# A change to a kernel

A Trainium2 kernel in raw Bass. Each change is traced through the code before it is run; then its result is given, and at the end why.

## The inputs

From the reference program:

~~~python
kernel_name = 'mk_conv_preact_d2_conv_nchw256_r4_df77d2'
~~~

The reference program's inputs, by name, type and shape:

~~~text
x: float32 [8, 64, 16, 16]
L0_conv_in_proj_w: float32 [324, 64]
L0_conv_conv_w: float32 [128, 4]
L0_conv_conv_b: float32 [128]
L0_conv_dt_bias: float32 [4]
L0_conv_A_log: float32 [4]
L0_conv_D: float32 [4]
L0_conv_norm_w: float32 [64]
L0_conv_out_proj_w: float32 [64, 128]
L0_conv_se_w1: float32 [16, 64]
L0_conv_se_b1: float32 [16]
L0_conv_se_w2: float32 [64, 16]
L0_conv_se_b2: float32 [64]
L1_conv_bn1_g: float32 [64]
L1_conv_bn1_b: float32 [64]
L1_conv_bn1_m: float32 [64]
L1_conv_bn1_v: float32 [64]
L1_conv_conv1_w: float32 [64, 64, 3, 3]
L1_conv_bn2_g: float32 [64]
L1_conv_bn2_b: float32 [64]
L1_conv_bn2_m: float32 [64]
L1_conv_bn2_v: float32 [64]
L1_conv_conv2_w: float32 [64, 64, 3, 3]
L1_conv_threshold: float32 [1]
~~~

## The kernel

This version passes the check below. Parts that the changes do not touch are left out, as marked.

~~~python
from contextlib import ExitStack
import numpy as np
import concourse.bass as bass
from concourse import mybir
ALU = mybir.AluOpType
ACT = mybir.ActivationFunctionType
AX = mybir.AxisListType
F32 = mybir.dt.float32
BF16 = mybir.dt.bfloat16
P = 128
BATCH, CH, SIDE = 8, 64, 16
TOK = SIDE * SIDE
HALF_B = BATCH // 2
COLS = HALF_B * TOK
BANK = 512
HEADS, HDIM, NST, TAPS = 4, 16, 32, 4
CHUNK = 64
TILES = BATCH * TOK // P
IH = TILES * HEADS
# ... lines 20 to 22 left out
GRP = 16
GROUPS = IH // GRP
SELK = 2 * PARTS * GRP
# ... lines 26 to 36 left out
V_TH = 27
V_DTB, V_ALOG = 28, 32
V_PAIR = 36
V_N = 36 + P
K_ID, K_HALF, K_ROW, K_DELTA, K_SEL = 0, 128, 320, 384, 448
K_N = 480
L_1, L_2, L_3, L_N = 0, 64, 96, 128
A_XS, A_B, A_C, A_Z, A_DT = 0, 64, 96, 128, 192
A_TAP = 128
A_N = 208
B_Z0, B_X0, B_O1, B_O2, B_F1, B_F2 = 0, 64, 128, 192, 256, 288
B_N = 416
UP = TAPS - 1 + TOK
def build(nc, x, wa, cw, wb, vec, cst, c1n, c1t, c2t, out):
    with ExitStack() as ctx:
        def sb(name, shape, dt=F32):
            return ctx.enter_context(nc.sbuf_tensor(name, shape, dt))
        def sem(name):
            return ctx.enter_context(nc.semaphore(name))
        x_sb = sb("x_sb", [P, HALF_B, TOK])
        wa_sb = sb("wa_sb", [P, A_N])
        wb_sb = sb("wb_sb", [P, B_N])
        vc = sb("vc", [P, V_N])
# ... lines 60 to 63 left out
        ident = cs[:, K_ID:K_ID + P]
        pair = vc[:, V_PAIR:V_PAIR + P]
        half_ones = cs[:, K_HALF:K_HALF + P]
        one_row = cs[0:1, K_HALF:K_HALF + CH]
# ... lines 68 to 78 left out
        xc = sb("xc", [P, HALF_B, TOK])
        bc = sb("bc", [P, 2, TOK])
        csilu = sb("csilu", [P, 2, TOK])
        dtx = sb("dtx", [P, IH])
        dta = sb("dta", [P, IH])
        dtb = sb("dtb", [P, IH])
        dtz = sb("dtz", [P, IH])
        dtp = sb("dtp", [P, IH])
        dt = sb("dt", [P, IH])
        aexp = sb("aexp", [P, HEADS])
        dam = sb("dam", [P, P])
        rem = sb("rem", [P, IH])
        damp = sb("damp", [P, GROUPS, 2, PARTS, GRP], BF16)
        rsel = sb("rsel", [P, CHUNK], BF16)
        sel = sb("sel", [SELK, GRP, P], BF16)
        rows3 = sb("rows3", [SELK, GROUPS, CHUNK], BF16)
        onesq = sb("onesq", [P, P])
        upto = sb("upto", [P, P])
# ... lines 97 to 104 stand in the diff
        mm = sb("mm", [P, TILES, HEADS, CHUNK])
        bt = sb("bt", [P, 4, 4, NST])
        xdz = sb("xdz", [P, TILES, HEADS, 2, HDIM])
        x2a = sb("x2a", [CH, TILES, HEADS, HDIM])
        x2b = sb("x2b", [P, 2, 4, 2, CH])
        hc = sb("hc", [P, 3, 2, CH])
        zbf = sb("zbf", [P, BANK], BF16)
        sz = sb("sz", [P, COLS])
        sg0 = sb("sg0", [P, COLS])
        g0 = sb("g0", [P, COLS])
        lxb = sb("lxb", [P, COLS])
        dtw = sb("dtw", [P, IH, HDIM])
# ... lines 117 to 151 left out
        wk2 = sb("wk2", [P, 9, CH], BF16)
        wsum = sb("wsum", [P, 4])
        wjunk = sb("wjunk", [P, W33])
        wmv = sb("wmv", [P, 2, 2])
        aw = sb("aw", [P, 2])
        mxs = sb("mxs", [1, CH])
        mxr = sb("mxr", [1, 1])
        sc = sb("sc", [P, 64])
# ... lines 160 to 166 stand in the diff
        ld_x0, ld_x1, ld_wa, ld_cw, ld_vec, ld_cst, ld_wb = (
            sem(n) for n in ("ld_x0", "ld_x1", "ld_wa", "ld_cw", "ld_vec", "ld_cst", "ld_wb"))
        ld_w1n, ld_w1t, ld_w2t = (sem(n) for n in ("ld_w1n", "ld_w1t", "ld_w2t"))
        st_out = sem("st_out")
        dve_step, pool_step = sem("dve_step"), sem("pool_step")
        zero_bf, zero_dam, zero_xdz, zero_conv, zero_eps, masks_ready = (
            sem(n) for n in ("zero_bf", "zero_dam", "zero_xdz", "zero_conv", "zero_eps", "masks_ready"))
        sel_ready, delta_ready = sem("sel_ready"), sem("delta_ready")
        mv_ready, msq_ready, gm_ready, var_ready, rstd_ready, nbias_ready, u_dve, u_act = (
            sem(n) for n in ("mv_ready", "msq_ready", "gm_ready", "var_ready", "rstd_ready", "nbias_ready", "u_dve", "u_act"))
        ones_ready, cw_ready, tap_ready, zero_u = (sem(n) for n in ("ones_ready", "cw_ready", "tap_ready", "zero_u"))
        xs_proj, b_proj, c_proj, dt_proj, z_proj, z0_proj, x0_proj = (
            sem(n) for n in ("xs_proj", "b_proj", "c_proj", "dt_proj", "z_proj", "z0_proj", "x0_proj"))
# ... lines 180 to 187 stand in the diff
        dt_wide, prefix_sums, lxb_ready, yd_zero, yd_ready, ydx_ready = (
            sem(n) for n in ("dt_wide", "prefix_sums", "lxb_ready", "yd_zero", "yd_ready", "ydx_ready"))
        xt_ready, bt_ready, bt_sb, xd_ready, x2_ready = (
            sem(n) for n in ("xt_ready", "bt_ready", "bt_sb", "xd_ready", "x2_ready"))
        s_ready, h_ready, yi_ready, ya_ready = (sem(n) for n in ("s_ready", "h_ready", "yi_ready", "ya_ready"))
        yg_ready, ysq_ready, ssq_ready, r0_ready, rr_ready, rr_wide, yn_ready, o_ready = (
            sem(n) for n in ("yg_ready", "ysq_ready", "ssq_ready", "r0_ready", "rr_ready", "rr_wide", "yn_ready", "o_ready"))
        osum_ready, osq_ready, oxs_ready, mom_ready = (
            sem(n) for n in ("osum_ready", "osq_ready", "oxs_ready", "mom_ready"))
        s4_ready, f1_ready, f1_sb, f2_ready, sg_ready, x1_ready = (
            sem(n) for n in ("s4_ready", "f1_ready", "f1_sb", "f2_ready", "sg_ready", "x1_ready"))
        onep_ready, res_ready, relu1, h1_ready, conv1, relu2, h2_ready, conv2, o_done = (
            sem(n) for n in ("onep_ready", "res_ready", "relu1", "h1_ready", "conv1", "relu2", "h2_ready", "conv2", "o_done"))
        a4_ready, aw_ready, mxr_ready, norm_ready, hard_ready, w_mm, w_copy, w_pool, w_act = (sem(n) for n in ("a4_ready", "aw_ready", "mxr_ready", "norm_ready", "hard_ready", "w_mm", "w_copy", "w_pool", "w_act"))
        std_ready, w_norm, w_int, wq_ready, bn_ready, norm_w_ready, abs_sum, act_sum, w_stats, bn1_ready = (
            sem(n) for n in ("std_ready", "w_norm", "w_int", "wq_ready", "bn_ready", "norm_w_ready", "abs_sum", "act_sum", "w_stats", "bn1_ready"))
# ... lines 204 to 207 left out
        def wide(ap, n):
            return ap.unsqueeze(2).broadcast_to([ap.shape[0], ap.shape[1], n])
        @block.sync
        def _(sp):
            sp.dma_start(x_sb[:, 0:2, :], x[:, 0:2, :]).then_inc(ld_x0, 16)
            sp.dma_start(vc[:, :], vec).then_inc(ld_vec, 16)
            sp.dma_start(wa_sb[:, :], wa).then_inc(ld_wa, 16)
# ... lines 215 to 223 left out
        def _(pe):
            mul = nc.tensor.matmul
            def pair_stats(bank, col, turn):
# ... lines 227 to 230 left out
                mul(o[:, :, 1], pair, msq[:, :], start=False, stop=True).then_inc(gm_ready, 1)
# ... lines 232 to 245 left out
            for j in range(2):
                for b in range(2):
# ... lines 248 to 251 left out
                    for k in range(2):
                        col = HEADS * tile(j, b, k)
                        at = TAPS - 1 + P * k
                        last = mul(ps[:, DTB, col:col + 8], u[:, 2 * j + b, at:at + P], wa_sb[:, A_DT + 8 * j:A_DT + 8 * j + 8],
# ... lines 256 to 262 left out
            def state_projection(at, bank_col):
                for k in range(TAPS):
                    for h, j, p in halves:
                        for b in range(2):
                            q = 32 * (2 * p + b)
                            last = mul(ps[q:q + 32, BC[j], bank_col:bank_col + TOK], wtap[half(h), k, at:at + 32],
# ... lines 269 to 271 left out
            def x_projection(k):
                for h, j, p in halves:
                    last = mul(ps[half(p), XS[j], :], wtap[half(h), k, A_XS:A_XS + CH], u[half(h), 2 * j:2 * j + 2, k:k + TOK],
# ... lines 275 to 282 left out
            mul(ps[:, STAT, 0:1], pair, aw[:, 0:1], start=True, stop=True).then_inc(w_mm, 1)
# ... lines 284 to 291 left out
            mul(pairs[:, 0], after2[:, :], by_k[:, :, 0, :], start=True, stop=True)
            mul(pairs[:, 1], after2[:, :], by_k[:, :, 0, :], start=True, stop=False)
            mul(pairs[:, 1], half_ones[:, 0:1].broadcast_to([P, P]), by_k[:, :, 1, :], start=False, stop=True).then_inc(sums_ready, 1)
            def prefix(j, *ts):
                for t in ts:
                    at = HEADS * (8 * j + 2 * t)
                    last = mul(ps[:, LXB[j], P * t:P * t + P], dtw[:, at:at + 8, :].rearrange("p i d -> p (i d)"), upto[:, :],
                               start=True, stop=True)
                return last
            pe.wait_ge(dt_wide, 1)
            prefix(0, 0, 1, 2, 3).then_inc(prefix_sums, 1)
            prefix(1, 0, 1)
            pe.wait_ge(lx_ready, 1)
            pe.wait_ge(parts_ready, 2)
            pe.wait_ge(sel_ready, 2)
            for g in range(GROUPS):
                last = mul(ps[0:SELK, DTB, 256 + CHUNK * g:256 + CHUNK * g + CHUNK],
# ... lines 309 to 314 stand in the diff
                j, i4 = divmod(g, 4)
                o = ps[:, SPREAD[g % 2], :].rearrange("p (b h t) -> p b h t", b=2, t=CHUNK)
                for head in range(HEADS):
                    last = mul(o[:, :, head, :], sel[:, HEADS * i4 + head, :], rows3[:, 2 * j:2 * j + 2, :], start=True, stop=True)
                last.then_inc(spread, 1)
            def inner_products(p, b):
                s = slice(64 * p + 32 * b, 64 * p + 32 * b + 32)
                for j in range(2):
                    for c in range(4):
                        k, c2 = divmod(c, 2)
                        t = slice(CHUNK * c, CHUNK * c + CHUNK)
                        col = CHUNK * (4 * j + 2 * k + p)
                        last = mul(ps[half(c2), GB[b], col:col + CHUNK], bc[s, j, t], csilu[s, j, t],
# ... lines 328 to 338 stand in the diff
                    last = mul(ps[half(p), bank[j], :], at[half(h), :], u[half(h), 2 * j:2 * j + 2, TAPS - 1:UP], start=True, stop=True,
                               tile_position=(CH * h, CH * p))
                last.then_inc(done, 1)
            pe.wait_ge(rows_sb, 1)
            spread_rows(0)
            spread_rows(1)
            pe.wait_ge(lxb_ready, 2)
            x_projection(0)
            spread_rows(2)
            x_projection(1)
            spread_rows(3)
# ... lines 350 to 393 stand in the diff
                    o = ps[32 * q:32 * q + 32, HB, :].rearrange("p (c j e) -> p c j e", j=2, e=CH)[:, :, j, :]
                    for c in (0, 2):
                        k = c // 2
# ... lines 397 to 402 stand in the diff
                    for k in range(2):
                        for e in range(2):
                            for p in range(2):
                                for pr in range(2):
                                    q0 = 64 * p + 32 * pr
                                    i, head = tile(j, b, k, p), 2 * pr + e
                                    col = CHUNK * (2 * b + k)
# ... lines 410 to 417 stand in the diff
                for p in range(2):
                    for b in range(2):
                        q = 2 * p + b
                        s = slice(32 * q, 32 * q + 32)
                        for c in range(1, 4):
                            col = CHUNK * (4 * j + c)
                            last = mul(ps[half(p), YI[b], col:col + CHUNK], hc[s, c - 1, j, :],
                                       csilu[s, j, CHUNK * c:CHUNK * c + CHUNK], start=True, stop=True, tile_position=(32 * q, 64 * p))
                last.then_inc(yi_ready, 1)
            def gated_share(j):
                for b in range(2):
                    for p in range(2):
                        h = p ^ j
                        at = BANK * j + TOK * b
                        mul(ps[half(h), PO[2 * j + b], 0:TOK], wb_sb[half(p), B_O1:B_O1 + CH], g0[half(p), at:at + TOK],
                            start=True, stop=False, tile_position=(CH * p, CH * h))
            def squares(j):
# ... lines 435 to 437 left out
                for t in range(4):
                    at = slice(BANK * j + P * t, BANK * j + P * t + P)
                    last = mul(ps[:, SSQ[j], 2 * t:2 * t + 2], ysq[:, at], cs[:, K_HALF + CH * j:K_HALF + CH * j + P:CH], start=False, stop=(t == 3))
                last.then_inc(ssq_ready, 1)
            def widen(j, b):
                for k in range(2):
                    for p in range(2):
                        i = tile(j, b, k, p ^ j)
                        last = mul(ps[half(p), RB[j][b], P * k:P * k + P], rr[:, i:i + 1].broadcast_to([P, CH]), ident, start=True, stop=True)
                last.then_inc(rr_wide, 1)
            def project(j, b):
                pe.wait_ge(yn_ready, 2 * j + b + 1)
                for p in range(2):
                    h = p ^ j
                    at = BANK * j + TOK * b
                    last = mul(ps[half(h), PO[2 * j + b], 0:TOK], wo2[half(p), :], yn[half(p), at:at + TOK],
                               start=False, stop=True, tile_position=(CH * p, CH * h))
                last.then_inc(o_ready, 1)
            def out_sums(j):
                for p in range(2):
                    h = p ^ j
                    mul(ps[half(h), OSUM[j], 16:18], wb_sb[half(p), B_O1:B_O1 + CH], g0s[half(p), 2 * j:2 * j + 2],
                        start=True, stop=False, tile_position=(CH * p, CH * h))
                    last = mul(ps[half(h), OSUM[j], 16:18], wo2[half(p), :], ysum[half(p), 2 * j:2 * j + 2],
                               start=False, stop=True, tile_position=(CH * p, CH * h))
                last.then_inc(osum_ready, 1)
            pe.wait_ge(xd_ready, 4)
            pe.wait_ge(m_ready, 1)
# ... lines 466 to 478 stand in the diff
            gated_share(1)
            keep_warm(2, YA[0][1])
            squares(1)
            pe.wait_ge(rr_ready, 1)
            widen(0, 0)
            widen(0, 1)
            pe.wait_ge(norm_w_ready, 1)
# ... lines 486 to 497 left out
            mul(ps[0:32, SE[1], 0:4], wb_sb[:, B_F1:B_F1 + 32], s4[:, :], start=True, stop=True).then_inc(f1_ready, 1)
# ... lines 499 to 502 left out
            mul(ps[:, SE[1], 4:8], wb_sb[0:32, B_F2:B_F2 + P], f1[:, :], start=True, stop=True).then_inc(f2_ready, 1)
            keep_warm(4, CONV[0])
            pe.wait_ge(mom_ready, 4)
            mul(sums2, pair, mom[:, :, :], start=False, stop=True).then_inc(gm_ready, 1)
            keep_warm(16, CONV[0])
            def conv(turn, wk, src):
                for tap in range(9):
                    dy, dx = divmod(tap, 3)
                    for far in range(2):
                        b = turn + 2 * far
                        for row in (0, CH):
                            col = CH - row if far else row
                            last = mul(ps[col:col + CH, CONV[turn] + far, 0:TOK], wk[row:row + CH, tap, :],
# ... lines 516 to 527 left out
        def _(act):
            go = nc.scalar.activation
# ... lines 530 to 533 left out
            act.dma_start(wb_sb[:, :], wb).then_inc(ld_wb, 16)
            act.wait_ge(ld_vec, 16)
            go(aexp[:, :], vc[:, V_ALOG:V_ALOG + HEADS], ACT.Exp).then_inc(a_ready, 1)
            act.wait_ge(ld_w1n, 16)
            go(wjunk[:, :], w1n[:, :], ACT.Abs, accum_out=aw[:, 0:1]).then_inc(abs_sum, 1)
            act.wait_ge(abs_sum, 1)
            go(wjunk[:, :], w1n[:, :], ACT.Copy, accum_out=wsum[:, 0:1]).then_inc(act_sum, 1)
            act.wait_ge(nbias_ready, 1)
            act.wait_ge(zero_u, 1)
            for b in (1, 3):
                go(u[:, b, TAPS - 1:UP], x_sb[:, b, :], ACT.Identity, scale=rstd[:, b:b + 1], bias=nbias[:, b:b + 1]).then_inc(u_act, 1)
            def spread_of(c, w):
                act.wait_ge(act_sum, 3 * c + 1)
                go(wmv[:, c, 0:1], wsum[:, c:c + 1], ACT.Copy, scale=1.0 / W33).then_inc(act_sum, 1)
                go(wsum[:, 2 + c:3 + c], wsum[:, c:c + 1], ACT.Copy, scale=-1.0 / (W33 * W33 ** 0.5)).then_inc(act_sum, 1)
# ... lines 549 to 552 left out
            go(dta[:, :], ps[:, DTB, 0:IH], ACT.Abs).then_inc(dt_neg, 1)
            act.wait_ge(dt_neg, 1)
            go(dtb[:, :], dta[:, :], ACT.Exp, scale=-1.0).then_inc(dt_exp, 1)
# ... lines 556 to 558 left out
            go(wjunk[:, :], w2t[:, :], ACT.Copy, accum_out=wsum[:, 1:2]).then_inc(act_sum, 1)
# ... lines 560 to 562 left out
            for c2 in range(2):
                s = slice(64 * c2, 64 * c2 + 64)
                go(dam[s, IH * c2:IH * c2 + IH], dtp[s, :], ACT.Exp, scale=-1.0).then_inc(da_ready, 1)
            act.wait_ge(sums_ready, 1)
            go(lx[:, :], ps[:, DTB, CHUNK:CHUNK + L_N], ACT.Exp, scale=-1.0).then_inc(lx_ready, 1)
            act.wait_ge(w_mm, 1)
            go(sc[:, 0:1], ps[:, STAT, 0:1], ACT.Copy, scale=1.0 / W33)
            go(mxs[:, :], ps[0:1, STAT, 8:8 + CH], ACT.Copy).then_inc(w_copy, 1)
            for j in range(2):
                act.wait_ge(prefix_sums, j + 1)
                go(lxb[:, BANK * j:BANK * j + BANK], ps[:, LXB[j], :], ACT.Exp, scale=-1.0).then_inc(lxb_ready, 1)
            spread_of(1, w2t)
            act.wait_ge(b_proj, 1)
# ... lines 576 to 603 stand in the diff
            def squared(j):
                act.wait_ge(yg_ready, j + 1)
                go(ysq[:, BANK * j:BANK * j + BANK], yg[:, BANK * j:BANK * j + BANK], ACT.Square).then_inc(ysq_ready, 1)
            def first_root(j):
                act.wait_ge(ssq_ready, j + 1)
                go(r0[:, 8 * j:8 * j + 8], ps[:, SSQ[j], 0:8], ACT.Abs_reciprocal_sqrt, scale=1.0 / CH).then_inc(r0_ready, 1)
            def out_square(b):
                act.wait_ge(o_ready, b + 1)
                if b % 2 == 1:
                    act.wait_ge(oxs_ready, b)
                go(junk_a[:, :], ps[:, PO[b], 0:TOK], ACT.Square,
                   accum_out=osq[:, b:b + 1]).then_inc(osq_ready, 1)
                act.wait_ge(osq_ready, b + 1)
            def scaled_weights(c, w, ld):
                act.wait_ge(ld, 16)
                go(w[:, :], w[:, :], ACT.Relu, scale=sc[:, 40 + c:41 + c], bias=sc[:, 44 + c:45 + c]).then_inc(w_norm, 1)
# ... lines 620 to 627 left out
            act.wait_ge(w_pool, 1)
            go(sc[:, 26:27], sc[:, 24:25], ACT.Sigmoid, scale=-1.0).then_inc(w_act, 1)
# ... lines 630 to 633 left out
            go(f1[:, :], ps[0:32, SE[1], 0:4], ACT.Relu, scale=1.0 / TOK, bias=vc[0:32, V_SB1:V_SB1 + 1]).then_inc(f1_sb, 1)
            out_square(3)
            act.wait_ge(f2_ready, 1)
            go(sg[:, :], ps[:, SE[1], 4:8], ACT.Sigmoid, bias=vc[:, V_SB2:V_SB2 + 1]).then_inc(sg_ready, 1)
            act.wait_ge(a4_ready, 2)
            for b in (2, 3):
                go(qa[:, b, :], x1[:, b, :], ACT.Relu, scale=a4[:, b:b + 1], bias=b4[:, b:b + 1]).then_inc(relu1, 1)
            def residual_term(b):
                go(res[:, b, :], x1[:, b, :], ACT.Identity, scale=onep[:, b:b + 1], bias=nbias[:, b:b + 1]).then_inc(res_ready, 1)
# ... lines 643 to 654 left out
        def _(dve):
# ... lines 656 to 661 left out
            ts, tt, stt = vec_.tensor_scalar, vec_.tensor_tensor, vec_.scalar_tensor_tensor
            def channel_stats(turn):
                for b in range(HALF_B):
                    last = vec_.bn_aggr(mv[:, b, :], st[:, b, :])
# ... lines 666 to 679 left out
            for m, ld in enumerate((ld_x0, ld_x1)):
                dve.wait_ge(ld, 16)
                for b in (2 * m, 2 * m + 1):
                    last = vec_.bn_stats(st[:, b, :], x_sb[:, b, :])
# ... lines 684 to 693 left out
            tt(wtap[:, :, :], ps[:, CWB, :].rearrange("p (k c) -> p k c", k=TAPS),
               wa_sb[:, 0:A_TAP].unsqueeze(1).broadcast_to([P, TAPS, A_TAP]), ALU.mult).then_inc(tap_ready, 1)
# ... lines 696 to 698 left out
            ts(dtx[:, :], ps[:, DTB, 0:IH], 0.0, None, ALU.max).then_inc(dt_arg, 1)
# ... lines 700 to 710 left out
            tt(dtp[:, :].rearrange("p (i h) -> p i h", h=HEADS), dt[:, :].rearrange("p (i h) -> p i h", h=HEADS),
               aexp[:, :].unsqueeze(1).broadcast_to([P, TILES, HEADS]), ALU.mult).then_inc(dt_ready, 1)
            def parts(step):
                for c2 in range(2):
# ... lines 715 to 719 left out
                    elif step == 1:
                        ins = tt(r3, d, damp[s, :, c2, 0, :], ALU.subtract)
                    elif step == 2:
                        ins = vec_.tensor_copy(damp[s, :, c2, 1, :], r3)
                    else:
                        ins = tt(damp[s, :, c2, 2, :], r3, damp[s, :, c2, 1, :], ALU.subtract).then_inc(parts_ready, 1)
# ... lines 726 to 729 left out
                seal(parts(step))
            parts(3)
            dve.wait_ge(w_copy, 1)
            vec_.tensor_reduce(mxr[:, :], mxs[:, :], AX.X, ALU.max).then_inc(mxr_ready, 1)
            dve.wait_ge(row_ready, 1)
            vec_.tensor_copy(rows3[:, :, :], ps[0:SELK, DTB, 256:512].rearrange("p (g t) -> p g t", t=CHUNK)).then_inc(rows_sb, 1)
            def products(g):
                dve.wait_ge(spread, g + 1)
# ... lines 738 to 775 stand in the diff
                tt(mm[:, i4, :, :], ell[:, j, :, b, :, :], g, ALU.mult).then_inc(m_ready, 1)
            def decayed(j):
                at = slice(BANK * j, BANK * j + BANK)
                later = lambda ap: ap.rearrange("p (b t) -> p b t", b=2)[:, :, CHUNK:TOK]
                dve.wait_ge(yi_ready, 2)
                tt(later(yd[:, at]), ps[:, YI[0]:YI[0] + 2, TOK * j + CHUNK:TOK * j + TOK], later(lxb[:, at]), ALU.mult).then_inc(yd_ready, 1)
                dve.wait_ge(yd_ready, j + 1)
                stt(ydx[:, at], xc[:, 2 * j:2 * j + 2, :].rearrange("p b t -> p (b t)"), vc[:, V_D:V_D + 1], yd[:, at],
                    ALU.mult, ALU.add).then_inc(ydx_ready, 1)
            def gated_y(j):
                at = slice(BANK * j, BANK * j + BANK)
# ... lines 787 to 790 left out
                seal(tt(y1[:, at].rearrange(by_chunk, c=2, t=CHUNK),
                        ps[:, a0:a0 + 2, 0:4 * CHUNK].rearrange("p c (m t) -> p m c t", t=CHUNK),
                        ydx[:, at].rearrange(by_chunk, c=2, t=CHUNK), ALU.add))
                tt(yg[:, at], y1[:, at], sz[:, at], ALU.mult).then_inc(yg_ready, 1)
            def integer_weights(c, w, wk):
                dve.wait_ge(w_norm, c + 1)
                seal(ts(w[:, :], w[:, :], LEVELS, MAGIC, ALU.min, ALU.add))
                ts(wk[:, :, :].rearrange("p a c -> p (a c)"), w[:, :], MAGIC, LEVELS / 2, ALU.subtract, ALU.subtract).then_inc(wq_ready, 1)
            def gate_product(b):
# ... lines 800 to 806 stand in the diff
                dve.wait_ge(r0_ready, j + 1)
                seal(stt(rt[:, at], ps[:, SSQ[j], 0:8], -0.5 / CH, r0[:, at], ALU.mult, ALU.mult))
                seal(tt(rt[:, at], rt[:, at], r0[:, at], ALU.mult))
                stt(rr[:, at], rt[:, at], 1.5, r0[:, at], ALU.add, ALU.mult).then_inc(rr_ready, 1)
            def normalize(j, b):
                at = slice(BANK * j + TOK * b, BANK * j + TOK * b + TOK)
                dve.wait_ge(rr_wide, 2 * j + b + 1)
                stt(yn[:, at], ps[:, RB[j][b], 0:TOK], 1.0, yg[:, at], ALU.mult, ALU.mult,
                    accum_out=ysum[:, 2 * j + b:2 * j + b + 1]).then_inc(yn_ready, 1)
            def out_times_x(turn, b):
                dve.wait_ge(o_ready, b + 1)
                if b % 2 == 0:
                    dve.wait_ge(osq_ready, b + 1)
# ... lines 820 to 838 stand in the diff
            integer_weights(0, w1t, wk1)
            root(1)
            normalize(0, 0)
            normalize(0, 1)
            normalize(1, 0)
            normalize(1, 1)
            out_times_x(0, 1)
            out_times_x(1, 0)
# ... lines 847 to 850 left out
            def residual(b):
                stt(x1[:, b, :], ps[:, PO[b], 0:TOK], sg[:, b:b + 1], x_sb[:, b, :],
                    ALU.mult, ALU.add).then_inc(x1_ready, 1)
            dve.wait_ge(s4_ready, 1)
            dve.wait_ge(sg_ready, 1)
            stt(mom[:, :, 0], s4[:, :], 1.0 / TOK, sg[:, :], ALU.mult, ALU.mult).then_inc(mom_ready, 1)
            dve.wait_ge(osq_ready, 4)
            stt(mt[:, :], osq[:, :], 0.5, sg[:, :], ALU.mult, ALU.mult).then_inc(mom_ready, 1)
            dve.wait_ge(mom_ready, 2)
            tt(mt[:, :], mt[:, :], oxs[:, :], ALU.add).then_inc(mom_ready, 1)
            dve.wait_ge(mom_ready, 3)
            stt(mom[:, :, 1], mt[:, :], 2.0 / TOK, sg[:, :], ALU.mult, ALU.mult).then_inc(mom_ready, 1)
# ... lines 863 to 870 left out
            ts(b4[:, :], nbias[:, :], bnp[:, 0:1], bnp[:, 1:2], ALU.mult, ALU.add).then_inc(a4_ready, 1)
# ... lines 872 to 878 left out
            def round_off(bs):
                ts(h1[:, bs, 1:1 + SIDE, 1:1 + SIDE], qb[:, bs, :].rearrange("p b (y x) -> p b y x", x=SIDE), MAGIC, MAGIC,
                   ALU.add, ALU.subtract).then_inc(h1_ready, 1)
# ... lines 882 to 900 left out
            stt(o_sb[:, ROUNDS[0], :], ps[:, CONV[0]:CONV[0] + 2, 0:TOK], 2.0 / (LEVELS * LEVELS), res[:, ROUNDS[0], :],
                ALU.mult, ALU.add).then_inc(o_done, 1)
            dve.wait_ge(res_ready, 4)
            dve.wait_ge(conv2, 2)
            for far in range(2):
                stt(o_sb[:, 1 + 2 * far, :], ps[:, CONV[1] + far, 0:TOK], 2.0 / (LEVELS * LEVELS), res[:, 1 + 2 * far, :],
                    ALU.mult, ALU.add).then_inc(o_done, 1)
        @block.gpsimd
        def _(pool):
# ... lines 910 to 921 left out
            gp.memset(xdz[:, :, :, :, :], 0.0).then_inc(zero_xdz, 1)
            pool.wait_ge(zero_xdz, 1)
# ... lines 924 to 934 left out
            gp.affine_select(upto[:, :], half_ones, [[1, P]], ALU.is_ge, 0.0, base=0, channel_multiplier=-1)
            gp.affine_select(after[:, :], half_ones, [[-1, P]], ALU.is_gt, 0.0, base=0, channel_multiplier=1)
            gp.affine_select(after2[:, :], onesq[:, :], [[-1, P]], ALU.is_gt, 0.0, base=0, channel_multiplier=1).then_inc(masks_ready, 1)
            pool.wait_ge(masks_ready, 1)
            gp.tensor_scalar(rsel[:, :], cs[:, K_ROW:K_ROW + CHUNK], 1.0, 0.0, ALU.mult, ALU.add).then_inc(sel_ready, 1)
            pool.wait_ge(sel_ready, 1)
            gp.tensor_scalar(sel[:, :, :].rearrange("p e (c s) -> p (e c) s", c=2), wide(cs[0:SELK, K_SEL:K_SEL + 2 * GRP], CHUNK),
                             1.0, 0.0, ALU.mult, ALU.add).then_inc(sel_ready, 1)
            pool.wait_ge(sel_ready, 2)
            gp.tensor_scalar(delta[:, :].rearrange("p (e t) -> p e t", t=CHUNK),
                             cs[:, K_DELTA:K_DELTA + CHUNK].unsqueeze(1).broadcast_to([P, 8, CHUNK]),
                             1.0, 0.0, ALU.mult, ALU.add).then_inc(delta_ready, 1)
            pool.wait_ge(delta_ready, 1)
# ... lines 948 to 953 stand in the diff
            pool.wait_ge(norm_w_ready, 1)
            seal(gp.memset(sc[:, 32:34], 0.5))
            seal(gp.memset(sc[:, 34:36], -1.0))
            seal(gp.tensor_scalar(bnp[:, 4:5], vc[:, V_V1:V_V1 + 1], EPS, None, ALU.add))
            seal(gp.tensor_scalar(bnp[:, 5:6], vc[:, V_V2:V_V2 + 1], EPS, None, ALU.add))
            seal(gp.tensor_tensor(bnp[:, 4:6], bnp[:, 4:6], mhalf[:, 0:2], ALU.pow))
            seal(gp.tensor_tensor(bnp[:, 4:5], bnp[:, 4:5], vc[:, V_G1:V_G1 + 1], ALU.mult))
            seal(gp.tensor_tensor(bnp[:, 5:6], bnp[:, 5:6], vc[:, V_G2:V_G2 + 1], ALU.mult))
            seal(gp.tensor_tensor(bnp[:, 6:7], bnp[:, 4:5], vc[:, V_M1:V_M1 + 1], ALU.mult))
            seal(gp.tensor_tensor(bnp[:, 7:8], bnp[:, 5:6], vc[:, V_M2:V_M2 + 1], ALU.mult))
            seal(gp.tensor_tensor(bnp[:, 6:7], vc[:, V_B1:V_B1 + 1], bnp[:, 6:7], ALU.subtract))
            seal(gp.tensor_tensor(bnp[:, 7:8], vc[:, V_B2:V_B2 + 1], bnp[:, 7:8], ALU.subtract))
# ... lines 966 to 971 stand in the diff
            seal(gp.tensor_tensor(sc[:, 2:3], sc[:, 0:1], sc[:, 1:2], ALU.mult))
            gp.tensor_tensor(sc[:, 24:25], vc[:, V_TH:V_TH + 1], sc[:, 2:3], ALU.subtract).then_inc(norm_ready, 1)
            pool.wait_ge(hard_ready, 1)
            gp.tensor_scalar(sc[:, 9:11], wmv[:, :, 0], sc[:, 8:9], None, ALU.mult).then_inc(w_pool, 1)
            pool.wait_ge(w_pool, 1)
            pool.wait_ge(w_copy, 3)
            seal(gp.tensor_tensor(sc[:, 15:16], sc[:, 12:13], sc[:, 34:35], ALU.pow))
            seal(gp.tensor_scalar(sc[:, 4:6], sc[:, 13:15], sc[:, 15:16], None, ALU.mult))
            seal(gp.tensor_tensor(sc[:, 6:8], wmv[:, :, 0], sc[:, 4:6], ALU.subtract))
            seal(gp.tensor_tensor(sc[:, 6:8], sc[:, 6:8], sc[:, 6:8], ALU.mult))
            seal(gp.tensor_tensor(sc[:, 6:8], sc[:, 6:8], wmv[:, :, 1], ALU.add))
            seal(gp.tensor_scalar(sc[:, 6:8], sc[:, 6:8], float(W33), None, ALU.mult))
            gp.tensor_scalar(sc[:, 16:18], sc[:, 6:8], sc[:, 8:9], None, ALU.mult).then_inc(w_pool, 1)
            pool.wait_ge(w_pool, 2)
            seal(gp.tensor_scalar(sc[:, 36:37], sc[:, 12:13], float(W33), -1.0, ALU.mult, ALU.add))
            seal(gp.tensor_tensor(sc[:, 36:37], sc[:, 36:37], sc[:, 34:35], ALU.pow))
            seal(gp.tensor_tensor(sc[:, 42:44], sc[:, 4:6], sc[:, 34:36], ALU.mult))
            pool.wait_ge(w_copy, 4)
# ... lines 990 to 995 left out
            gp.tensor_scalar(sc[:, 44:46], sc[:, 44:46], 1.0, LEVELS / 2, ALU.add, ALU.mult).then_inc(std_ready, 1)
# ... lines 997 to 1025 left out
def kernel(x, L0_conv_in_proj_w, L0_conv_conv_w, L0_conv_conv_b, L0_conv_dt_bias, L0_conv_A_log, L0_conv_D, L0_conv_norm_w,
# ... lines 1027 to 1036 left out
    for h in range(2):
# ... lines 1038 to 1042 left out
        for j in range(2):
            at = A_DT + 8 * j + 4 * (h ^ j)
# ... lines 1045 to 1053 left out
    for col, s, rep in ((V_CBX, slice(0, 64), 2), (V_CBB, slice(64, 96), 4), (V_CBC, slice(96, 128), 4)):
        vec[:, col] = np.tile(cb[s], rep)
    vec[:, V_D] = np.tile(np.repeat(np.asarray(L0_conv_D), HDIM), 2)
    for col, a in ((V_NW, L0_conv_norm_w), (V_G1, L1_conv_bn1_g), (V_B1, L1_conv_bn1_b), (V_M1, L1_conv_bn1_m),
                   (V_V1, L1_conv_bn1_v), (V_G2, L1_conv_bn2_g), (V_B2, L1_conv_bn2_b), (V_M2, L1_conv_bn2_m),
                   (V_V2, L1_conv_bn2_v), (V_SB2, L0_conv_se_b2)):
        vec[:, col] = np.tile(np.asarray(a), 2)
# ... lines 1061 to 1081 left out
~~~

## The check

Each version is built for the chip and then run in the instruction-level simulator with its race detector on. The run must end, and the outputs must be finite and agree with the reference within bounds. A version can fail by a data race, a semaphore race, a deadlock, NaN or inf, wrong values, a read of memory that it has not written, or a refusal by the build. The simulator fills memory that was never written with NaN and refuses most reads of bytes that still belong to an earlier tile. The race detector takes semaphore waits and drains, with what follows from them, as order. Queue order serves between TensorE's matmuls and transposes, except in the row-tile case below; on another engine it does not order a compute instruction's write after an earlier compute instruction's read, whatever the distance. It also counts as data races, when nothing orders them, two engines on one PSUM bank and 32-partition quadrant, reads included; two matmuls from different row tiles of one tiling mode into one bank and quadrant; and two Pool instructions in which different Q7 cores both read or both write the same 16 partitions, the cores being counted from each operand's start partition. A wait on an engine's compute instruction covers its earlier compute instructions. Most reads of SBUF or PSUM bytes last written under another tensor's name are refused, padding included.

## Change 1, to the kernel above

~~~diff
--- before.py
+++ after.py
@@ -97,8 +97,9 @@
         after = sb("after", [P, P])
         after2 = sb("after2", [P, P])
         lx = sb("lx", [P, L_N])
-        dl1 = sb("dl1", [P, IH])
-        dl23 = sb("dl23", [P, 2, 4, 8])
+        dtv = sb("dtv", [P, IH, HDIM])
+        dtc = sb("dtc", [P, HALF_B, TOK])
+        xd = sb("xd", [P, HALF_B, TOK])
         delta = sb("delta", [P, BANK])
         ell = sb("ell", [P, 2, 4, 2, HEADS, CHUNK])
         gsb = sb("gsb", [P, TILES, CHUNK])
@@ -160,7 +161,8 @@
         bnp = sb("bnp", [P, 8])
         ps = ctx.enter_context(nc.psum_tensor("ps", [P, 8, BANK], F32))
         XS, BC, DTB, STAT, WARM, CWB = (0, 1), (2, 3), 4, 7, 6, 0
-        LXB, SPREAD, GB, ZB, XTB, BTB = (0, 1), (5, 6), (2, 3), (2, 3), (0, 1), 4
+        LXB, SPREAD, GB, ZB, XTB, BTB = (0, 1), (5, 6), (2, 3), (5, 6), (0, 1), 4
+        DTC, X0B = 7, (2, 3)
         HB, YI, YA, SSQ, RB, PO = 4, (5, 6), ((0, 1), (2, 3)), (0, 2), ((1, 3), (0, 2)), (4, 7, 5, 6)
         SE, OSUM, CONV = (0, 1), (1, 3), (2, 5)
         ROUNDS = (slice(0, 4, 2), slice(1, 4, 2))
@@ -180,8 +182,8 @@
         x_silu, b_silu, c_silu = (sem(n) for n in ("x_silu", "b_silu", "c_silu"))
         a_ready, dt_arg, dt_neg, dt_exp, dt_ready, da_ready, parts_ready = (
             sem(n) for n in ("a_ready", "dt_arg", "dt_neg", "dt_exp", "dt_ready", "da_ready", "parts_ready"))
-        row_ready, rows_sb, sums_ready, lx_ready, dl_ready = (
-            sem(n) for n in ("row_ready", "rows_sb", "sums_ready", "lx_ready", "dl_ready"))
+        row_ready, rows_sb, sums_ready, lx_ready, dtv_ready, dtc_ready, dtc_sb, xdt_ready = (
+            sem(n) for n in ("row_ready", "rows_sb", "sums_ready", "lx_ready", "dtv_ready", "dtc_ready", "dtc_sb", "xdt_ready"))
         spread, scanned = sem("spread"), sem("scanned")
         silu_z, z0_silu, gated0 = sem("silu_z"), sem("z0_silu"), sem("gated0")
         g_half, g_ready, g_sb, m_ready = (sem(n) for n in ("g_half", "g_ready", "g_sb", "m_ready"))
@@ -309,6 +311,11 @@
                            damp[:, g, :, :, :].rearrange("p c a e -> p (c a e)"), rsel[:, :], start=True, stop=True)
             last.then_inc(row_ready, 1)
             prefix(1, 2, 3).then_inc(prefix_sums, 1)
+            def channel_steps(j):
+                for t in range(4):
+                    at = HEADS * (8 * j + 2 * t)
+                    last = mul(ps[:, DTC, P * t:P * t + P], dtv[:, at:at + 8, :].rearrange("p i d -> p (i d)"), ident, start=True, stop=True)
+                last.then_inc(dtc_ready, 1)
             def spread_rows(g):
                 if g >= 2:
                     pe.wait_ge(scanned, g - 1)
@@ -328,11 +335,11 @@
                                    start=True, stop=True, tile_position=(s.start, CH * c2))
                 last.then_inc(g_half if p == 0 else g_ready, 1)
             def x_to_tokens(j):
-                pe.wait_ge(x_silu, j + 1)
+                pe.wait_ge(xdt_ready, j + 1)
                 for b in range(2):
                     for k in range(2):
                         col = P * (2 * b + k)
-                        last = nc.tensor.transpose(ps[:, XTB[j], col:col + P], xc[:, 2 * j + b, P * k:P * k + P], ident)
+                        last = nc.tensor.transpose(ps[:, XTB[j], col:col + P], xd[:, 2 * j + b, P * k:P * k + P], ident)
                 last.then_inc(xt_ready, 1)
             def gate(bank, at, done):
                 for h, j, p in halves:
@@ -350,44 +357,48 @@
             x_projection(2)
             spread_rows(4)
             x_projection(3).then_inc(xs_proj, 1)
+            spread_rows(5)
+            pe.wait_ge(dtv_ready, 1)
+            pe.wait_ge(w_copy, 1)
+            channel_steps(0)
             pe.wait_ge(mxr_ready, 1)
-            mul(ps[0:CH, STAT, 80:81], one_row, mxr[:, :], start=True, stop=True)
-            mul(ps[CH:P, STAT, 80:81], one_row, mxr[:, :], start=True, stop=True).then_inc(w_mm, 1)
+            mul(ps[0:CH, DTB, 80:81], one_row, mxr[:, :], start=True, stop=True)
+            mul(ps[CH:P, DTB, 80:81], one_row, mxr[:, :], start=True, stop=True).then_inc(w_mm, 1)
+            spread_rows(6)
+            pe.wait_ge(dtc_sb, 1)
+            channel_steps(1)
+            spread_rows(7)
             pe.wait_ge(b_silu, 1)
-            pe.wait_ge(c_silu, 1)
-            pe.wait_ge(ld_wb, 16)
-            gate(ZB, wb_sb[:, B_Z0:B_Z0 + CH], z0_proj)
-            spread_rows(5)
-            pe.wait_ge(x_silu, 2)
-            x_to_tokens(0)
-            x_to_tokens(1)
-            spread_rows(6)
+            pe.wait_ge(w_copy, 2)
             for j in range(2):
                 for k in range(2):
                     last = nc.tensor.transpose(ps[:, BTB, P * (2 * j + k):P * (2 * j + k) + P], bc[:, j, P * k:P * k + P], ident)
             last.then_inc(bt_ready, 1)
-            spread_rows(7)
-            pe.wait_ge(z0_silu, 2)
+            pe.wait_ge(x_silu, 2)
+            x_to_tokens(0)
+            pe.wait_ge(c_silu, 1)
             for b in range(2):
                 inner_products(0, b)
+            x_to_tokens(1)
             for b in range(2):
                 pe.wait_ge(g_half, b + 1)
                 inner_products(1, b)
+            pe.wait_ge(scanned, 8)
+            pe.wait_ge(ld_wb, 16)
+            gate(ZB, wb_sb[:, B_Z0:B_Z0 + CH], z0_proj)
+            pe.wait_ge(g_sb, 2)
+            gate(X0B, wb_sb[:, B_X0:B_X0 + CH], x0_proj)
             pe.wait_ge(w_pool, 1)
             pe.wait_ge(w_stats, 2)
+            pe.wait_ge(dtc_sb, 2)
             mul(ps[:, STAT, 96:99], half_ones, sc[:, 8:11], start=True, stop=True).then_inc(w_mm, 1)
-            pe.wait_ge(g_sb, 2)
-            gate(ZB, wb_sb[:, B_X0:B_X0 + CH], x0_proj)
-            pe.wait_ge(scanned, 8)
-            gate(SPREAD, wa_sb[:, A_Z:A_Z + CH], z_proj)
             pe.wait_ge(bt_sb, 1)
             pe.wait_ge(x2_ready, 6)
             for j in range(2):
                 for q in range(4):
                     p, b = divmod(q, 2)
                     o = ps[32 * q:32 * q + 32, HB, :].rearrange("p (c j e) -> p c j e", j=2, e=CH)[:, :, j, :]
-                    for c in (1, 2):
-                        mul(o[:, c], bt[:, 2 * j, q, :], x2b[:, c - 1, 2 * j + b, p, :], start=(j == 0 and c == 1), stop=False)
+                    mul(o[:, 1:3], bt[:, 2 * j, q, :], x2b[:, :, 2 * j + b, p, :], start=(j == 0), stop=False)
             for j in range(2):
                 for q in range(4):
                     p, b = divmod(q, 2)
@@ -397,6 +408,8 @@
                         last = mul(o[:, c], bt[0:CH, 2 * j + k, q, :], x2a[:, tile(j, b, k, p), :, :], start=False,
                                    stop=(j == 1 and c == 2), tile_position=(0, 32 * q))
             last.then_inc(s_ready, 1)
+            pe.wait_ge(z0_silu, 2)
+            gate(ZB, wa_sb[:, A_Z:A_Z + CH], z_proj)
             def inside(j, b):
                 for c2 in range(2):
                     s = half(c2)
@@ -410,8 +423,6 @@
                                     last = mul(ps[q0:q0 + 32, YA[j][c2], col:col + CHUNK], xdz[s, i, head, :, :], mm[s, i, head, :],
                                                start=(b, k, e) == (0, 0, 0), stop=(b, k, e) == (1, 1, 1), tile_position=(64 * c2, q0))
                 return last
-            pe.wait_ge(w_pool, 2)
-            mul(ps[:, STAT, 112:114], half_ones, sc[:, 16:18], start=True, stop=True).then_inc(w_mm, 1)
             pe.wait_ge(h_ready, 1)
             pe.wait_ge(silu_z, 2)
             for j in range(2):
@@ -466,13 +477,15 @@
             inside(0, 0)
             pe.wait_ge(m_ready, 2)
             inside(0, 1).then_inc(ya_ready, 1)
+            pe.wait_ge(w_pool, 2)
+            mul(ps[:, STAT, 112:114], half_ones, sc[:, 16:18], start=True, stop=True).then_inc(w_mm, 1)
             pe.wait_ge(gated0, 4)
-            pe.wait_ge(w_copy, 4)
-            gated_share(0)
             pe.wait_ge(m_ready, 3)
             inside(1, 0)
             pe.wait_ge(m_ready, 4)
             inside(1, 1).then_inc(ya_ready, 1)
+            pe.wait_ge(w_copy, 4)
+            gated_share(0)
             pe.wait_ge(zero_eps, 1)
             squares(0)
             pe.wait_ge(ydx_ready, 2)
@@ -576,28 +589,42 @@
             go(bc[:, :, :], ps[:, BC[0]:BC[0] + 2, 0:TOK], ACT.Silu, bias=vc[:, V_CBB:V_CBB + 1]).then_inc(b_silu, 1)
             act.wait_ge(c_proj, 1)
             go(csilu[:, :, :], ps[:, BC[0]:BC[0] + 2, TOK:2 * TOK], ACT.Silu, bias=vc[:, V_CBC:V_CBC + 1]).then_inc(c_silu, 1)
+            def channel_steps(j):
+                act.wait_ge(dtc_ready, j + 1)
+                go(dtc[:, 2 * j:2 * j + 2, :], ps[:, DTC, :].rearrange("p (b t) -> p b t", b=2), ACT.Copy).then_inc(dtc_sb, 1)
             act.wait_ge(xs_proj, 1)
             for j in range(2):
                 go(xc[:, 2 * j:2 * j + 2, :], ps[:, XS[j], :].rearrange("p (b t) -> p b t", b=2), ACT.Silu,
                    bias=vc[:, V_CBX:V_CBX + 1]).then_inc(x_silu, 1)
+            channel_steps(0)
             act.wait_ge(w_mm, 2)
-            go(sc[:, 1:2], ps[:, STAT, 80:81], ACT.Copy).then_inc(w_copy, 1)
-            act.wait_ge(z0_proj, 1)
-            for j in range(2):
-                go(sg0[:, BANK * j:BANK * j + BANK], ps[:, ZB[j], :], ACT.Silu).then_inc(z0_silu, 1)
+            go(sc[:, 1:2], ps[:, DTB, 80:81], ACT.Copy).then_inc(w_copy, 1)
+            channel_steps(1)
             act.wait_ge(bt_ready, 1)
             go(bt[:, :, :, :].rearrange("p c q n -> p (c q n)"), ps[:, BTB, :], ACT.Copy).then_inc(bt_sb, 1)
+            def head_blocks(j):
+                act.wait_ge(x2_ready, 3 * j + 3)
+                heads = ps[:, XTB[j], :].rearrange("p (i r e d) -> p i r e d", r=2, e=2, d=HDIM)
+                to = xdz[:, 8 * j:8 * j + 8, :, :, :].rearrange("p i (r e) a d -> p i r e a d", e=2)
+                for e in range(2):
+                    go(to[:, :, :, e, e, :], heads[:, :, :, e, :], ACT.Copy).then_inc(xd_ready, 1)
             g_by_b = gsb[:, :, :].rearrange("p (j b i) t -> p b j (i t)", j=2, b=2)
             for b in range(2):
                 act.wait_ge(g_ready, b + 1)
                 go(g_by_b[:, b], ps[:, GB[b], :].rearrange("p (j c) -> p j c", j=2), ACT.Copy).then_inc(g_sb, 1)
+            act.wait_ge(z0_proj, 1)
+            for j in range(2):
+                go(sg0[:, BANK * j:BANK * j + BANK], ps[:, ZB[j], :], ACT.Silu).then_inc(z0_silu, 1)
             act.wait_ge(w_mm, 3)
             go(sc[:, 12:15], ps[:, STAT, 96:99], ACT.Copy).then_inc(w_copy, 1)
+            act.wait_ge(zero_xdz, 1)
+            head_blocks(0)
+            head_blocks(1)
+            act.wait_ge(s_ready, 1)
+            go(hc[:, :, :, :].rearrange("p c j e -> p (c j e)"), ps[:, HB, 0:6 * CH], ACT.Copy).then_inc(h_ready, 1)
             act.wait_ge(z_proj, 1)
             for j in range(2):
-                go(sz[:, BANK * j:BANK * j + BANK], ps[:, SPREAD[j], :], ACT.Silu).then_inc(silu_z, 1)
-            act.wait_ge(s_ready, 1)
-            go(hc[:, :, :, :].rearrange("p c j e -> p (c j e)"), ps[:, HB, 0:6 * CH], ACT.Copy).then_inc(h_ready, 1)
+                go(sz[:, BANK * j:BANK * j + BANK], ps[:, ZB[j], :], ACT.Silu).then_inc(silu_z, 1)
             go(preload[:, :], vc[:, V_V1:V_V1 + 1], ACT.Abs_reciprocal_sqrt)
             act.wait_ge(w_mm, 4)
             go(sc[:, 18:20], ps[:, STAT, 112:114], ACT.Copy).then_inc(w_copy, 1)
@@ -738,38 +765,23 @@
                 dst = ell[:, g // 4, g % 4, :, :, :].rearrange("p b h t -> p (b h t)")
                 vec_.tensor_tensor_scan(dst, ps[:, SPREAD[g % 2], :], delta[:, :], 0.0, ALU.mult, ALU.add).then_inc(scanned, 1)
             dve.wait_ge(delta_ready, 1)
-            for g in range(7):
+            for g in range(2 * GROUPS):
                 products(g)
-            dve.wait_ge(norm_ready, 1)
-            tt(sc[:, 8:9], sc[:, 2:3], vc[:, V_TH:V_TH + 1], ALU.is_gt).then_inc(hard_ready, 1)
-            products(7)
-            dve.wait_ge(lx_ready, 1)
-            tt(dl1[0:CH, :], dt[0:CH, :], lx[0:CH, L_1:L_1 + IH], ALU.mult)
-            dt_k0 = dt[:, :].rearrange("p (m k e) -> p m k e", k=2, e=8)[:, :, 0, :]
-            tt(dl23[:, :, :, :], dt_k0.unsqueeze(1).broadcast_to([P, 2, 4, 8]),
-               lx[:, L_2:L_N].rearrange("p (z m e) -> p z m e", z=2, e=8), ALU.mult).then_inc(dl_ready, 1)
-            dt_v = dt[:, :].rearrange("p (i r e) -> p i r e", r=2, e=2)
-            xdz_v = xdz[:, :, :, :, :].rearrange("p i (r e) a d -> p i r e a d", e=2)
-            def dt_x(j):
+            def x_to_end(j):
                 dve.wait_ge(xt_ready, j + 1)
-                src = ps[:, XTB[j], :].rearrange("p (i r e d) -> p i r e d", r=2, e=2, d=HDIM)
-                for e in range(2):
-                    i8 = slice(8 * j, 8 * j + 8)
-                    tt(xdz_v[:, i8, :, e, e, :], src[:, :, :, e, :],
-                       dt_v[:, i8, :, e].unsqueeze(3).broadcast_to([P, 8, 2, HDIM]), ALU.mult).then_inc(xd_ready, 1)
-            def x_to_end(j):
+                ends = lx[:, L_2:L_N].rearrange("p (z m e) -> p z m e", z=2, e=8)
                 x_t = ps[:, XTB[j], :].rearrange("p (b k e d) -> p b k e d", b=2, k=2, d=HDIM)
                 tt(x2a[:, 8 * j:8 * j + 8, :, :].rearrange("p i e d -> p (i e) d"),
                    ps[0:CH, XTB[j], :].rearrange("p (e d) -> p e d", d=HDIM),
-                   wide(dl1[0:CH, 32 * j:32 * j + 32], HDIM), ALU.mult).then_inc(x2_ready, 1)
+                   wide(lx[0:CH, L_1 + 32 * j:L_1 + 32 * j + 32], HDIM), ALU.mult).then_inc(x2_ready, 1)
                 for z in range(2):
                     tt(x2b[:, z, 2 * j:2 * j + 2, :, :].rearrange("p b h (e d) -> p b (h e) d", d=HDIM), x_t[:, :, 0],
-                       dl23[:, z, 2 * j:2 * j + 2, :].unsqueeze(3).broadcast_to([P, 2, 8, HDIM]), ALU.mult).then_inc(x2_ready, 1)
-            dve.wait_ge(zero_xdz, 1)
-            dve.wait_ge(dl_ready, 1)
-            for j in range(2):
-                dt_x(j)
-                x_to_end(j)
+                       ends[:, z, 2 * j:2 * j + 2, :].unsqueeze(3).broadcast_to([P, 2, 8, HDIM]), ALU.mult).then_inc(x2_ready, 1)
+            dve.wait_ge(lx_ready, 1)
+            x_to_end(0)
+            dve.wait_ge(norm_ready, 1)
+            tt(sc[:, 8:9], sc[:, 2:3], vc[:, V_TH:V_TH + 1], ALU.is_gt).then_inc(hard_ready, 1)
+            x_to_end(1)
             def blocks(j, b):
                 i4 = slice(8 * j + 4 * b, 8 * j + 4 * b + 4)
                 g = gsb[:, i4, :].unsqueeze(2).broadcast_to([P, 4, HEADS, CHUNK])
@@ -800,7 +812,7 @@
                 at = slice(TOK * b, TOK * b + TOK)
                 dve.wait_ge(x0_proj, 1)
                 dve.wait_ge(z0_silu, 2)
-                stt(g0[:, at], ps[:, ZB[b // 2], TOK * (b % 2):TOK * (b % 2) + TOK], 1.0, sg0[:, at], ALU.mult, ALU.mult,
+                stt(g0[:, at], ps[:, X0B[b // 2], TOK * (b % 2):TOK * (b % 2) + TOK], 1.0, sg0[:, at], ALU.mult, ALU.mult,
                     accum_out=g0s[:, b:b + 1]).then_inc(gated0, 1)
             def root(j):
                 at = slice(8 * j, 8 * j + 8)
@@ -820,19 +832,20 @@
                 stt(junk_v[:, :], ps[:, PO[b], 0:TOK], 1.0, x_sb[:, b, :], ALU.mult, ALU.mult,
                     accum_out=oxs[:, b:b + 1]).then_inc(oxs_ready, 1)
                 dve.wait_ge(oxs_ready, turn + 1)
+            dve.wait_ge(scanned, 8)
+            dve.wait_ge(g_sb, 1)
+            blocks(0, 0)
             dve.wait_ge(g_sb, 2)
-            blocks(0, 0)
             blocks(0, 1)
             blocks(1, 0)
+            blocks(1, 1)
             for b in range(HALF_B):
                 gate_product(b)
             dve.wait_ge(yd_zero, 1)
             dve.wait_ge(lxb_ready, 2)
-            dve.wait_ge(scanned, 8)
             decayed(0)
             dve.wait_ge(silu_z, 2)
             gated_y(0)
-            blocks(1, 1)
             decayed(1)
             gated_y(1)
             root(0)
@@ -948,6 +961,8 @@
             pool.wait_ge(dt_ready, 1)
             gp.tensor_scalar(dtw[:, :, :], wide(dtp[:, :], HDIM), 1.0, 0.0, ALU.mult, ALU.add).then_inc(dt_wide, 1)
             pool.wait_ge(dt_wide, 1)
+            gp.tensor_scalar(dtv[:, :, :], wide(dt[:, :], HDIM), 1.0, 0.0, ALU.mult, ALU.add).then_inc(dtv_ready, 1)
+            pool.wait_ge(dtv_ready, 1)
             pool.wait_ge(ld_vec, 16)
             pool.wait_ge(ld_wb, 16)
             gp.tensor_scalar(wo2[:, :], wb_sb[:, B_O2:B_O2 + CH], vc[:, V_NW:V_NW + 1], None, ALU.mult).then_inc(norm_w_ready, 1)
@@ -966,6 +981,11 @@
             seal(gp.tensor_scalar(bnp[:, 0:1], bnp[:, 4:5], LEVELS, None, ALU.mult))
             gp.tensor_scalar(bnp[:, 1:2], bnp[:, 6:7], LEVELS, None, ALU.mult).then_inc(bn1_ready, 1)
             pool.wait_ge(bn1_ready, 1)
+            for j in range(2):
+                bs = slice(2 * j, 2 * j + 2)
+                pool.wait_ge(x_silu, j + 1)
+                pool.wait_ge(dtc_sb, j + 1)
+                gp.tensor_tensor(xd[:, bs, :], xc[:, bs, :], dtc[:, bs, :], ALU.mult).then_inc(xdt_ready, 1)
             pool.wait_ge(w_copy, 2)
             pool.wait_ge(w_stats, 2)
             seal(gp.tensor_tensor(sc[:, 1:2], sc[:, 1:2], sc[:, 34:35], ALU.pow))
~~~

### Trace

1. The diff, hunk by hunk.
 - SBUF: `dl1`, `dl23` go; `dtv` [P,64,16], `dtc` and `xd` [P,4,256] come (IH = 16·4 = 64).
 - Banks: ZB moves from (2,3) to (5,6); new DTC = 7, X0B = (2,3).
 - Semaphores: `dl_ready` goes; `dtv_ready`, `dtc_ready`, `dtc_sb`, `xdt_ready` come.
 - PE: `channel_steps` into bank 7; `x_to_tokens` reads `xd`; the max broadcast moves from bank 7 to bank 4 column 80; gates, inner products and transposes reordered; the state matmul becomes N = 128; the fourth `w_mm` and `gated_share(0)` move later.
 - ACT: copies of `dtc`, `head_blocks`, reordered copies.
 - DVE: eight products run together, `dt_x` goes, `x_to_end` uses `lx` alone, `blocks` reordered.
 - Pool: `dtv`, then `xd = xc*dtc`.

2. Space. Removed are 64+64 floats, 512 bytes. Added are 1024 floats three times, 12288 bytes. Growth is 11776 bytes per partition; the full total cannot be formed because many allocations are left out.

3. `dtv` to `dtc`. Pool waits `dt_ready`, writes `dtv` from `dt`, increments `dtv_ready`; PE waits 1. For t = 0, j = 0, `dtv[:, 0:8, :]` gives 128 stationary columns, and `ident` as moving operand yields `dtv.T`: row = 16·e+d, column = token. The prefix uses the same slicing for `lxb`, so the row layout agrees with `xc`. Bank 7 gets 512 columns for each j.

4. Does bank 7 collide with STAT readers? PE waits `w_copy` ≥ 1 before `channel_steps(0)`; that increment sits on `mxs`, after the `sc[:, 0:1]` read on the same ACT queue, and a wait covers earlier instructions. Earlier DVE users of STAT (group statistics) precede `u`, hence the projections that PE waited on. `channel_steps(1)` waits `dtc_sb` ≥ 1. The 96:99 matmul waits `dtc_sb` ≥ 2. ACT reads 96:99 after `w_mm` 3. The fourth `w_mm` writes 112:114 after `w_pool` ≥ 2, which follows `w_copy` ≥ 3, so the reader of 96:99 is finished. Closed.

5. Bank 4. Its users are DTB, the row sums at 256:512, the mxr cells at column 80, BTB and HB. At the mxr write, could ACT still read `lx` at columns 64:192? PE waited `lx_ready` before the row sums. Could DVE still read 256:512 for `rows3`? PE waited `rows_sb`. The write at 80:81 is then read by ACT under `w_mm` ≥ 2. The two mxr matmuls use K = 1 on row 0 and different output halves, hence one row tile. BTB transposes wait `w_copy` ≥ 2, so the reader is done. HB waits `bt_sb`. Closed.

6. Does `w_mm` ≥ 2 count correctly? The first increment is on the column-0 matmul; any mxs transpose is in omitted lines 275-282, but the number of increments is unchanged there. Order 1, 2, 3, 4 on PE is retained.

7. Circular waits on the front: PE `spread_rows(5)` waits `scanned` ≥ 4. DVE first computes `mxr`, then `rows3`, then the scans, so none waits on later PE work. `spread_rows(7)` waits `scanned` ≥ 6. `channel_steps(1)` waits `dtc_sb` 1: ACT gets there after `xs_proj`, both x silu and `dtc_ready` 1. ACT also runs `spread_of(1, w2t)` and `b_proj`, `c_proj` before. Are these projections issued earlier on PE? State projections stand before x projections in the unseen lines and ACT's order there is unchanged. DVE after the scans waits `lx_ready`, then `xt_ready` 1.

8. Pool. Before `xd`, it seals the bn values and waits `x_silu` j+1, `dtc_sb` j+1. It also waits `norm_w_ready`, its own. ACT's `dtc_sb` 2 needs `w_mm` ≥ 2, which needs `mxr_ready`, DVE, early. So `xdt_ready` 1 and 2 arrive. Then `w_copy` ≥ 2 and `w_stats` ≥ 2 lead to `norm_ready`. DVE waits `norm_ready` between `x_to_end(0)` and `x_to_end(1)`; that needs nothing from DVE later. Then `hard_ready`, `w_pool` 1. PE waits `w_pool` 1 after the gates. Acyclic so far.

9. Middle of PE: BTB, then `x_to_tokens(0)` into bank 0. Prior reader is ACT's x silu of bank 0; `x_silu` ≥ 2 is waited. `inner_products` write banks 2,3 after `b_silu` and `c_silu`. The `g_half` wait needs only DVE or ACT? `g_half` is incremented by PE itself after p = 0, at b+1, and orders row tiles between p = 0 and 1. Within p = 0, is bank GB[b] written from two row tiles? `s.start` = 0 for b = 0 and 32 for b = 1, one row tile per bank. Closed.

10. Gates. Z0 into banks 5,6 waits `scanned` ≥ 8, all readers finished. `gate` uses two row halves: its `halves` tuple gives (h,j,p), and row tile h writes column half p of bank j; inside a bank and half only one h occurs. X0 into banks 2,3 waits `g_sb` ≥ 2. Z into banks 5,6 waits `z0_silu` ≥ 2. Are the row tiles against earlier matmuls in the same bank ordered? Each such wait is on a reader that waited those matmuls. Later YI in banks 5,6 waits `silu_z` 2; `yi` against ACT's reads is closed. YA[1] = (2,3) is written by `inside(1,0)` after `gated0` ≥ 4. YA[0] = (0,1) by `inside(0,0)` after `xd_ready` ≥ 4, after ACT read banks 0,1; DVE reads finished under `x2_ready` 6.

11. ACT and DVE reading XTB together: `head_blocks(j)` waits `x2_ready` ≥ 3j+3. For j = 0 this is 3, all three DVE reads of bank 0; for j = 1 it is 6. The two engines never share the bank. DVE's read of bank 1 after 3 may overlap ACT on bank 0, a different bank.

12. ACT cycle check: `head_blocks` follows `w_mm` 3, which needs PE past z0 and x0 gates and `w_pool` 1. ACT reaches it after `g_sb` and `z0_silu`; PE needs `g_sb` 2 first and issues z0 earlier. `s_ready` needs `x2_ready` 6 and `bt_sb`. Then PE waits `z0_silu`, gates z, waits `h_ready`: ACT copies `hc` after `s_ready`, then `z_proj`. No loop. Fourth `w_mm` now follows `inside(0,1)`, needing `m_ready` 2: DVE blocks need `g_sb` only. PE then waits `gated0` 4 and `m_ready` 4 and `w_copy` 4. DVE blocks all four, then gate products, then `decayed(0)` waits `yi_ready` 2, issued by PE before. `gated_y(0)` waits `ya_ready` presumably 1. Closed. But ACT's `w_copy` 4 sits before the `squared` work, needing `w_pool` 2, which needs `w_copy` 3. Closed.

13. `gated_share(0)` writes PO[0] and PO[1] = banks 4 and 7. Bank 4 is read by `hc` (waited `h_ready`); bank 7 by the `sc[:, 18:20]` copy, covered by `w_copy` ≥ 4. Moving it after `inside(1,1)` leaves banks disjoint.

14. HB matmul, N = 128. Output `o[:, 1:3]` is [32,2,64], stride 128 in columns; `x2b[:, :, 2j+b, p, :]` is [P,2,64]. Start was j = 0, c = 1 alone; the start clears the bank for quadrant q, then j = 1 at its own columns finds clear bits and overwrites. `c = 1` and `c = 2` at j = 0 both written by the starting matmul. c = 0 has no full-K term and is overwritten by the K = 64 one. Those K = 64 matmuls have row tile 64 against 128, in the same bank as before, with `tile_position=(0, 32*q)` for both. Values: `x2b` was x·dt·L; now the transposed `xd` times `lx`, the same product. `dl23` used `dt` of k = 0, matching `x_t[:, :, 0]`.

15. `xdz` is written by ACT through `to[:, :, :, e, e, :]`; shapes [P,8,2,16] on both sides. It waits `zero_xdz`. `xd_ready` reaches 4. Pool's `xd` product has SBUF operands only, and each half is partition-aligned. Is the DVE block order safe against `g_sb` = 1? `blocks(0,0)` takes tiles 8j+4b = 0..3, which the first copy `g_by_b[:, 0]` writes; `m_ready` 1 to 4 keeps the order (0,0),(0,1),(1,0),(1,1) that PE assumes. `blocks(1,0)` follows `g_sb` 2.

16. `gate_product` waits `x0_proj` and `z0_silu` 2 and reads X0B. `x0_proj` counts one through `done`. `sz` is read after `silu_z` 2.

17. Forecast. No cycle, collision or misindexed product emerged. The riskiest new access is ACT's `head_blocks` read of banks 0 and 1 beside DVE, closed by `act.wait_ge(x2_ready, 3 * j + 3)`; next is the bank 4 reuse, closed by `w_copy` 2. A pass is the forecast, with remaining doubt in the omitted lines.

Verdict before the run: it passes the check (chance of passing: 77 in 100).

### Result

The version passed the check. It also gave the right result on a Trainium2 chip.

## Why change 1 passed

A near version failed with a data race:

~~~text
RaceCondition: Single-core race (core 0)
READ(ell) without proper synchronization with prior op WRITE(ell) which is DVE instruction #48, but this READ is only synchronized with DVE instructions through #47.
Prior Instruction I-1005 : DVE TensorScalarPtr wait:S[spread]>=7 out=[dt.float32@ell_set+3072:[[4096, 128], [1, 512]]] in=[dt.float32@ps_set+2560:[[4096, 128], [1, 512]], 0, dt.float32@delta_set:[[512, 128], [1, 512]]] op0=AluOpType.mult reverse0=False op1=AluOpType.add reverse1=False apply_transpose=False is_tensor_scalar_addr=False is_scalar_tensor_tensor=True is_tensor_tensor_scan=True negate_second_output=False  update:S[scanned]++1
[cut]
~~~

From that version to this one:

~~~diff
--- before.py
+++ after.py
@@ -833,4 +833,5 @@
                     accum_out=oxs[:, b:b + 1]).then_inc(oxs_ready, 1)
                 dve.wait_ge(oxs_ready, turn + 1)
+            dve.wait_ge(scanned, 8)
             dve.wait_ge(g_sb, 1)
             blocks(0, 0)
~~~

`blocks(j, b)` reads `ell[:, j, :, b, :, :]`. The same engine writes `ell` in the scans, scan g going to `ell[:, g // 4, g % 4]`. The checker's stated rule takes semaphore waits and drains, with what follows from them, as order; among compute instructions it lets queue order serve only between TensorE's matmuls and transposes, except in the row-tile case. The Trainium skill's VectorE page agrees that the per-op DRAIN does not make a same-engine read-after-write safe.

The kernel before change 1 held `dve.wait_ge(dl_ready, 1)` after `products(7)`. That wait on a later DVE instruction covered all eight scans. The change removes `dl_ready`, so the moved `dve.wait_ge(scanned, 8)` ahead of `blocks(0, 0)` has to cover them.

The near version lacks that line. Its message names the write to `ell` at offset 3072 under `wait:S[spread]>=7`. That is g = 6, since 1·2048 + 2·512 = 3072. `blocks(0, 0)` and `blocks(0, 1)` read only offsets below 2048, so the reader is likely `blocks(1, 0)`; the cut message does not print it.

Order through instruction #47, scan g = 5, fits `spread_rows(7)`, which waits for `scanned` 6 before the inner products behind `g_sb`. PE's own wait for `scanned` 8 comes after those products, so `g_sb` cannot carry it.

The trace in hindsight. No step decided the real risk: the pass was forecast without tracing the scans into `blocks`. Step 15 asks whether the block order is safe but tests only `gsb` and the `m_ready` order, and no step lists the wait that left with `dl_ready`.

Step 12 is false in "DVE blocks need g_sb only": `dve.wait_ge(scanned, 8)` precedes them. Step 14 is false in "with `tile_position=(0, 32*q)` for both": only the matmuls over `bt[0:CH, ...]` print it; the N = 128 line has none. Step 5's list of bank 4's users is incomplete: it leaves out `PO[0]`, which step 13 takes up.

Step 10 rests on the unprinted `halves`, step 12 on "presumably 1" for `ya_ready`, and steps 4, 6 and 7 partly on left-out lines. The pass settles these for the simulator, and the result reports a right chip run; no chip run of the near version is shown.

To carry over. When a change deletes a block that held a wait on a later instruction of the same engine, list which earlier writes that wait covered, and find the line that now orders each remaining same-engine read after them.
